# A change to a kernel

A Trainium2 kernel in raw Bass. Each change is traced through the code before it is run; then its result is given, and at the end why.

## The inputs

The reference program's inputs, by name, type and shape:

~~~text
L0_attn_x: float32 [4, 1024, 128]
L0_attn_w_qkv: float32 [384, 128]
L0_attn_b_qkv: float32 [384]
L0_attn_w_lepe: float32 [128, 1, 3]
L0_attn_b_lepe: float32 [128]
L0_ffn_g_shared: float32 [128]
L0_ffn_W1_s: float32 [2, 128, 512]
L0_ffn_b1_s: float32 [2, 512]
L0_ffn_W2_s: float32 [2, 512, 128]
L0_ffn_b2_s: float32 [2, 128]
L0_ffn_g_routed: float32 [128]
L0_ffn_W1_r: float32 [8, 128, 512]
L0_ffn_b1_r: float32 [8, 512]
L0_ffn_W2_r: float32 [8, 512, 128]
L0_ffn_b2_r: float32 [8, 128]
L0_ffn_centroids: float32 [128, 8]
~~~

## The kernel

This version passes the check below. Parts that the changes do not touch are left out, as marked.

~~~python
import concourse.bass as bass
from concourse import mybir
from contextlib import ExitStack
P = 128
C = 128
B, T = 4, 1024
NTOK = B * T
TILES = NTOK // P
BT = T // P
H, D = 16, 8
HG, J = 4, 4
GF = J * D
HID = 512
HT = HID // P
ES, ER = 2, 8
E = ES + ER
TOPK = 2
ROUTED = TOPK * NTOK // 512 + ER - 1
CH = 512
NCH = NTOK // CH
CT = CH // P
B1_AT, B2_AT = HID, HID + HT
W2_ROW = HID + HT + C
SCALE = float(D) ** -0.5
LN_EPS = 1e-5
RMS_EPS = 1.1920929e-07
F32 = mybir.dt.float32
F32R = mybir.dt.float32r
ALU = mybir.AluOpType
ACT = mybir.ActivationFunctionType
AX = mybir.AxisListType
def wait_apart(eng, sem, value, passed):
    eng.wait_ge(sem, value)
    eng.sem_inc(passed, 1)
class Chain:
    def __init__(self, eng, sem, base=0, passed=None):
        self.eng, self.sem, self.base, self.n, self.passed = eng, sem, base, 0, passed
    def did(self, ins):
        ins.then_inc(self.sem, 1)
        self.n += 1
        return ins
    def settle(self, apart=False):
        self.eng.wait_ge(self.sem, self.base + self.n)
        if apart:
            self.eng.sem_inc(self.passed, 1)
def prologue(nc, keep, ffn, io, psum):
    QT = BT
    STEPS = 6
    ZERO = ROUTED * C
    with ExitStack() as ctx:
        def sb(name, shape, dt=F32):
            return ctx.enter_context(nc.sbuf_tensor(name, shape, dt))
        def sem(name):
            return ctx.enter_context(nc.semaphore(name))
# ... lines 55 to 103 left out
        def _(sp):
            x_v = io["x"].rearrange("b (t p) c -> b p t c", p=P)
            for b in range(B):
                sp.dma_start(x_q[:, b, :, :], x_v[b, :, :, :]).then_inc(x_in[b], 16)
                if b == 0:
                    sp.dma_start(ident[:, :], io["ident"]).then_inc(const_in, 16)
                    sp.dma_start(gains[:, :], io["gains"]).then_inc(const_in, 16)
                    sp.dma_start(cent[:, :], io["cent"]).then_inc(const_in, 16)
                    sp.dma_start(ffn["rank"][:, :, :], io["rank"]).then_inc(const_in, 16)
            sp.dma_start(w1_in[:, :, :], io["w1"][:, 0:ES, :]).then_inc(w1_ld, 16)
            for k in ("before", "ones", "steps", "places"):
                sp.dma_start(ffn[k][:, :], io[k]).then_inc(count_in, 16)
            sp.dma_start(ffn["w2s"][:, :, :], io["w2"][:, 0:ES, :]).then_inc(ffn_in, 16)
            for k in ("wv", "cols", "gain_r"):
                sp.dma_start(ffn[k][:, :], io[k]).then_inc(ffn_in, 16)
            sp.wait_ge(zero_ok, 1)
            rows = ZERO // C
            blank = io["slots"].rearrange("(g p r) c -> g p (r c)", p=P, r=rows)
            for g in range(ROUTED * CH // (P * rows)):
                sp.dma_start(blank[g, :, :], zero[:, :]).then_inc(zero_st, 16)
            sp.wait_ge(zero_st, 16 * (ROUTED * CH // (P * rows)))
            sp.wait_ge(ffn_in, 64)
            sp.wait_ge(count_in, 64)
        @block.gpsimd
        def _(pool):
            nc.gpsimd.memset(zero[:, :], 0.0).then_inc(zero_ok, 1)
        @block.vector
        def _(dve):
            def batch(b):
                own_steps = Chain(dve, own, b * STEPS, passed)
                xb = x_q[:, b, :, :]
                dve.wait_ge(x_in[b], 16)
                for t in range(QT):
                    last = nc.vector.bn_stats(st[:, t, :], xb[:, t, :])
                own_steps.did(last)
                if b > 0:
                    low_parts(b - 1)
                own_steps.settle(apart=True)
                for t in range(QT):
                    last = nc.vector.bn_aggr(mv[:, t, :], st[:, t, :])
                own_steps.did(last)
                own_steps.settle()
                nc.vector.tensor_scalar(var_eps[:, :], mv[:, :, 1], LN_EPS, None, ALU.add).then_inc(var_ok, 1)
                dve.wait_ge(var_ok, b + 1)
                own_steps.did(nc.vector.reciprocal(rvar[:, :], var_eps[:, :]))
                own_steps.settle()
                own_steps.did(nc.vector.tensor_tensor(ms[:, :], mv[:, :, 1], rvar[:, :], ALU.mult))
                own_steps.settle()
                nc.vector.tensor_scalar(ms_eps[:, :], ms[:, :], RMS_EPS, None, ALU.add).then_inc(ms_ok, 1)
                dve.wait_ge(sd_ok, b + 1)
                own_steps.did(nc.vector.reciprocal(rstd[:, :], sd[:, :]))
                dve.wait_ge(rms_ok, b + 1)
                if b > 0:
                    dve.wait_ge(xr_ok, QT * b)
                own_steps.did(nc.vector.reciprocal(rrms[:, :], rms[:, :]))
                own_steps.settle()
                dve.sem_inc(rrms_ok, 1)
                for t in range(QT):
                    nc.vector.tensor_scalar(acc[:, b * QT + t, :], xb[:, t, :], mv[:, t, 0:1], rstd[:, t:t + 1],
                                            ALU.subtract, ALU.mult).then_inc(xn_ok, 1)
                assert own_steps.n == STEPS
            def low_parts(b):
                for h in range(2):
                    cols = slice(b * T + h * CH, b * T + (h + 1) * CH)
                    dve.wait_ge(xr_hi, 2 * b + h + 1)
                    nc.vector.scalar_tensor_tensor(ffn["xrl"][:, cols], tr_r[h][:, :], gains[:, 0:1],
                                                   ffn["xrh"][:, cols].bitcast(F32),
                                                   ALU.mult, ALU.subtract).then_inc(xrT_out, 1)
            dve.wait_ge(const_in, 16 * 4)
            for b in range(B):
                batch(b)
            for e in range(ES):
                dve.wait_ge(w1_hi, e + 1)
                nc.vector.tensor_tensor(ffn["w1l"][:, e, :], w1_in[:, e, :], ffn["w1h"][:, e, :].bitcast(F32),
                                        ALU.subtract).then_inc(w1_lo, 1)
            low_parts(B - 1)
        @block.scalar
        def _(act):
            act.wait_ge(const_in, 16 * 4)
            for b in range(B):
                act.wait_ge(var_ok, b + 1)
                nc.scalar.activation(sd[:, :], var_eps[:, :], ACT.Sqrt).then_inc(sd_ok, 1)
                act.wait_ge(ms_ok, b + 1)
                nc.scalar.activation(rms[:, :], ms_eps[:, :], ACT.Sqrt).then_inc(rms_ok, 1)
                act.wait_ge(rrms_ok, b + 1)
                for t in range(QT):
                    act.wait_ge(xn_ok, QT * b + t + 1)
                    nc.scalar.activation(xr_all[:, b * QT + t, :], acc[:, b * QT + t, :], ACT.Copy,
                                         scale=rrms[:, t:t + 1]).then_inc(xr_ok, 1)
                for h in range(2):
                    act.wait_ge(xnT_full, 2 * b + h + 1)
                    nc.scalar.activation(xnT[:, b * T + h * CH:b * T + (h + 1) * CH], tr_n[h][:, :],
                                         ACT.Copy).then_inc(xnT_out, 1)
                for h in range(2):
                    act.wait_ge(xrT_full, 2 * b + h + 1)
                    nc.scalar.activation(ffn["xrh"][:, b * T + h * CH:b * T + (h + 1) * CH], tr_r[h][:, :],
                                         ACT.Copy, scale=gains[:, 0:1]).then_inc(xr_hi, 1)
                if b == 1:
                    act.wait_ge(w1_ld, 16)
                    for e in range(ES):
                        nc.scalar.activation(ffn["w1h"][:, e, :], w1_in[:, e, :], ACT.Copy).then_inc(w1_hi, 1)
            act.wait_ge(logit_ok, 1)
            nc.scalar.activation(ffn["th"][:, :, :], logit[:, 0:TILES * ER].rearrange("p (t e) -> p t e", e=ER),
                                 ACT.Tanh, scale=0.5).then_inc(th_ok, 1)
            act.wait_ge(th_ok, 1)
        @block.tensor
        def _(pe):
            pe.wait_ge(const_in, 16 * 4)
            for b in range(B):
                for h in range(2):
                    pe.wait_ge(xn_ok, QT * b + 4 * (h + 1))
                    if b > 0:
                        pe.wait_ge(xnT_out, 2 * (b - 1) + h + 1)
                    for k in range(4):
                        last = nc.tensor.transpose(tr_n[h][:, k * P:(k + 1) * P], acc[:, b * QT + 4 * h + k, :],
                                                   ident[:, :])
                    last.then_inc(xnT_full, 1)
                for h in range(2):
                    pe.wait_ge(xr_ok, QT * b + 4 * (h + 1))
                    if b > 0:
                        pe.wait_ge(xrT_out, 2 * (b - 1) + h + 1)
                    for k in range(4):
                        last = nc.tensor.transpose(tr_r[h][:, k * P:(k + 1) * P], xr_all[:, b * QT + 4 * h + k, :],
                                                   ident[:, :])
                    last.then_inc(xrT_full, 1)
                pe.wait_ge(xnT_out, 2 * b + 2)
                for t in range(b * BT, (b + 1) * BT):
                    last = nc.tensor.matmul(logit[:, t * ER:(t + 1) * ER], xnT[:, t * P:(t + 1) * P], cent[:, :],
                                            start=True, stop=True)
            last.then_inc(logit_ok, 1)
def experts(nc, keep, ffn, io, psum):
    SHARED = NCH
    UNITS = SHARED + ROUTED
    LAG = 2
    HB = 4
    COUNT_AT, CONV_AT, TURN_AT = 4, 0, 5
    CONV_IN = {2: 0, 3: 1, 5: 2, 7: 3}
    SPARE, DEEP = 2, 3
    with ExitStack() as ctx:
        def sb(name, shape, dt=F32):
            return ctx.enter_context(nc.sbuf_tensor(name, shape, dt))
        def sem(name):
            return ctx.enter_context(nc.semaphore(name))
# ... lines 247 to 258 left out
        score = sb("score", [P, TILES, ER])
        left = sb("left", [P, TILES, ER])
        hit = sb("hit", [P, TILES, ER])
        pick = [sb(f"pick{i}", [P, TILES, ER]) for i in range(TOPK)]
        both = sb("both", [P, TILES, ER])
        part = sb("part", [P, TILES, ER])
        best = sb("best", [P, TILES])
        total = sb("total", [P, TILES])
        rtotal = sb("rtotal", [P, TILES])
# ... lines 268 to 277 left out
        slot = sb("slot", [P, TILES, ER])
# ... lines 279 to 290 left out
        moved_in = sem("f_moved_in")
# ... lines 292 to 313 left out
        def of(u):
            return ES * HT if u < SHARED else HT
        def hids_before(u):
            return ES * HT * min(u, SHARED) + HT * max(0, u - SHARED)
        def steps():
            return [(u, q) for u in range(UNITS) for q in range(of(u))]
        def next_at(u, q):
            return SHARED - 1 <= u < UNITS - 1 and q == (of(u) - 1 if u < SHARED else of(u) - 3)
        def batch_at(u, q, at):
            return CONV_IN.get(u) if q == at else None
        @block.sync
        def _(sp):
            x_v = io["slots"].rearrange("(k t p) c -> k p t c", p=P, t=CT)
            y_v = io["answers"].rearrange("(k t p) c -> k p t c", p=P, t=CT)
            e_now = [None] * DEEP
            def load_first(k):
                i = k % DEEP
                e_now[i] = sp.value_load(keep["expert"][0:1, k:k + 1], min_val=0, max_val=ER - 1)
                if k >= DEEP:
                    sp.wait_ge(x_lo_ok, k - DEEP + 1)
                    sp.wait_ge(w_lo_ok, k - DEEP + 1)
                sp.dma_start(w_raw[i][:, :], io["w1"][:, bass.ds(e_now[i] + ES, 1), :].rearrange("p a n -> p (a n)"))\
                  .then_inc(w1_in[i], 16)
                if k == 0:
                    sp.wait_ge(moved_in, 16 * TOPK * TILES)
                sp.dma_start(x_tok[i][:, :, :], x_v[k, :, :, :]).then_inc(x_in[i], 16)
            def load_second(k):
                i = k % DEEP
                if k >= DEEP:
                    sp.wait_ge(down_ok, hids_before(SHARED + k - DEEP + 1))
                    sp.wait_ge(y_out, SHARED + k - DEEP + 1)
                sp.dma_start(w_2[i][:, :], io["w2"][:, bass.ds(e_now[i] + ES, 1), :].rearrange("p a n -> p (a n)"))\
                  .then_inc(w2_in[i], 16)
            def store(k):
                sp.wait_ge(y_out, SHARED + k + 1)
                sp.dma_start(y_v[k, :, :, :], y_tok[k % SPARE][:, :, :]).then_inc(y_st[k % SPARE], 16)
            sp.wait_ge(listed, 1)
            for k in range(ROUTED + DEEP):
                if k < ROUTED:
                    load_first(k)
                if 1 <= k <= ROUTED:
                    load_second(k - 1)
                if k >= DEEP:
                    store(k - DEEP)
            for i in range(SPARE):
                sp.wait_ge(y_st[i], 16 * ((ROUTED + SPARE - 1 - i) // SPARE))
        @block.gpsimd
        def _(pool):
            pool.wait_ge(placed, 1)
            for t in range(TILES):
                for k in range(TOPK):
                    nc.gpsimd.indirect_dma_start(out=io["slots"], out_offset=bass.IndirectOffsetOnAxis(
                        ap=keep["slot"][:, k, t:t + 1], axis=0), in_=ffn["xr_all"][:, t, :], in_offset=None)\
                      .then_inc(moved_in, 16)
            pool.wait_ge(moved_in, 16 * TOPK * TILES)
        @block.tensor
        def _(pe):
            pe.sem_inc(passed, 1)
            def prepare(k):
                pe.wait_ge(x_in[k % DEEP], 16 * (k // DEEP + 1))
                if k == 0:
                    pe.wait_ge(turn_ok, 2 * B)
                elif k == 1:
                    pe.wait_ge(turn_ok, 2 * B)
                if k >= 2:
                    pe.wait_ge(x_lo_ok, k - 1)
                for t in range(CT):
                    last = nc.tensor.transpose(aux[k % 2][:, t * P:(t + 1) * P], x_tok[k % DEEP][:, t, :],
                                               ident[:, :])
                last.then_inc(aux_full, 1)
            def up(u, q):
                n = hids_before(u) + q
                bank = hid_ps[n % HB]
# ... lines 387 to 405 left out
            def down(u, q):
# ... lines 407 to 419 left out
                for t in range(CT):
                    last = nc.tensor.matmul(bank[:, t * P:(t + 1) * P], hidden[n % HB][:, t * P:(t + 1) * P], w2,
                                            start=q == 0 and t == 0, stop=q == of(u) - 1, skip_group_check=True)
                last.then_inc(down_ok, 1)
            def count():
                pe.wait_ge(both_ok, 1)
                flat = both[:, :, :].rearrange("p t e -> p (t e)")
                for i, lhs in enumerate(("before", "ones")):
                    nc.tensor.matmul(aux[i][:, 0:TILES * ER], ffn[lhs][:, :], flat, start=True, stop=True)\
                      .then_inc(rank_full, 1)
            def v_product(b):
                if b == 0:
                    pe.wait_ge(placed, 1)
                if b > 0:
                    pe.wait_ge(turn_ok, 2 * b)
                for h in range(2):
                    nc.tensor.matmul(aux[h][:, :], wv[:, :], xnT[:, b * T + h * CH:b * T + (h + 1) * CH],
                                     start=True, stop=True).then_inc(v_full, 1)
            def turn(b):
                pe.wait_ge(conv_ok, b + 1)
                pe.wait_ge(v_ok, 2 * b + 2)
                for h in range(2):
                    for t in range(CT):
                        last = nc.tensor.transpose(aux[h][:, t * P:(t + 1) * P],
                                                   lepe[:, (h * CT + t) * P:(h * CT + t + 1) * P], ident[:, :])
                    last.then_inc(turn_full, 1)
            order = steps()
            for i in range(len(order) + LAG):
# ... lines 448 to 461 left out
        def _(act):
            order = steps()
            def split(k):
                i = k % SPARE
                act.wait_ge(w1_in[k % DEEP], 16 * (k // DEEP + 1))
                if k >= SPARE:
                    act.wait_ge(hid_full, hids_before(SHARED + k - SPARE + 1))
                nc.scalar.activation(w_hi[i][:, :], w_raw[k % DEEP][:, :], ACT.Copy).then_inc(w_hi_ok, 1)
                act.wait_ge(aux_full, k + 1)
                nc.scalar.activation(x_hi[i][:, :], aux[k % 2][:, :], ACT.Copy,
                                     scale=ffn["gain_r"][:, 0:1]).then_inc(x_hi_ok, 1)
            for n, (u, q) in enumerate(order):
                if u < SHARED:
                    bias = ffn["w2s"][:, q // HT, B1_AT + q % HT:B1_AT + q % HT + 1]
                else:
                    k = u - SHARED
                    bias = w_2[k % DEEP][:, B1_AT + q:B1_AT + q + 1]
                    if q == 0:
                        act.wait_ge(w2_in[k % DEEP], 16 * (k // DEEP + 1))
                act.wait_ge(hid_full, n + 1)
                if n >= HB:
                    act.wait_ge(down_ok, n - HB + 1)
                nc.scalar.activation(hidden[n % HB][:, :], hid_ps[n % HB][:, :], ACT.Gelu, bias=bias)\
                  .then_inc(gelu_ok, 1)
                if batch_at(u, q, CONV_AT + 1) is not None:
                    b = CONV_IN[u]
                    for h in range(2):
                        act.wait_ge(v_full, 2 * b + h + 1)
                        if b > 0:
                            act.wait_ge(conv_ok, b)
                        nc.scalar.activation(v_pad[:, 1 + h * CH:1 + (h + 1) * CH], aux[h][:, :],
                                             ACT.Identity, bias=cols[:, 4:5]).then_inc(v_ok, 1)
                if next_at(u, q):
                    split(u + 1 - SHARED)
        @block.vector
        def _(dve):
            nc.vector.memset(nil[:, :], 0.0).then_inc(ready, 1)
            dve.wait_ge(ready, 1)
            def over_experts(m):
                return m.rearrange("p (t a) -> p t a", a=1).broadcast_to([P, TILES, ER])
            r = Chain(dve, route)
            def step(ins):
                r.did(ins)
                r.settle()
                return ins
            step(nc.vector.tensor_scalar(score[:, :, :], ffn["th"][:, :, :], 0.5, 0.5, ALU.mult, ALU.add))
            for k in range(TOPK):
                src = score if k == 0 else left
                step(nc.vector.reduce_max(best[:, :], src[:, :, :], axis=AX.X))
                step(nc.vector.tensor_tensor(hit[:, :, :], src[:, :, :], over_experts(best[:, :]), ALU.is_ge))
                step(nc.vector.tensor_tensor(hit[:, :, :], hit[:, :, :], ffn["rank"][:, :, :], ALU.mult))
                step(nc.vector.reduce_max(best[:, :], hit[:, :, :], axis=AX.X))
                step(nc.vector.tensor_tensor(pick[k][:, :, :], hit[:, :, :], over_experts(best[:, :]), ALU.is_equal))
                if k == 0:
                    step(nc.vector.scalar_tensor_tensor(left[:, :, :], pick[0][:, :, :], -4.0, score[:, :, :],
                                                        ALU.mult, ALU.add))
            nc.vector.tensor_tensor(both[:, :, :], pick[0][:, :, :], pick[1][:, :, :], ALU.add).then_inc(both_ok, 1)
            step(nc.vector.reduce_sum(total[:, :], score[:, :, :], axis=AX.X))
            step(nc.vector.reciprocal(rtotal[:, :], total[:, :]))
            for k in range(TOPK):
                step(nc.vector.tensor_tensor(part[:, :, :], pick[k][:, :, :], score[:, :, :], ALU.mult))
                step(nc.vector.reduce_sum(best[:, :], part[:, :, :], axis=AX.X))
                step(nc.vector.tensor_tensor(keep["gate"][:, k, :], best[:, :], rtotal[:, :], ALU.mult))
            dve.wait_ge(rank_full, 2)
            by_expert = "p (t e) -> p e t"
            step(nc.vector.tensor_copy(of_tile[:, :, :], aux[1][:, 0:TILES * ER].rearrange(by_expert, e=ER)))
            step(nc.vector.tensor_tensor_scan(running[:, :, :].rearrange("p e t -> p (e t)"),
                                              of_tile[:, :, :].rearrange("p e t -> p (e t)"),
                                              nil[:, :], 0.0, ALU.add, ALU.add))
            step(nc.vector.tensor_copy(upto[:, :], running[:, :, TILES - 1]))
            r.did(nc.vector.tensor_copy(count[:, 0:1], upto[:, 0:1]))
            step(nc.vector.tensor_tensor(count[:, 1:ER], upto[:, 1:ER], upto[:, 0:ER - 1], ALU.subtract))
            step(nc.vector.tensor_tensor(over[:, :, :],
                                         count[:, :].rearrange("p (e a) -> p e a", a=1).broadcast_to([P, ER, BT]),
                                         ffn["steps"][:, :].rearrange("p (a j) -> p a j", a=1).broadcast_to([P, ER, BT]),
                                         ALU.is_gt))
            step(nc.vector.reduce_sum(blocks[:, :], over[:, :, :], axis=AX.X))
            step(nc.vector.tensor_tensor_scan(blocks_upto[:, :], blocks[:, :], nil[:, 0:ER], 0.0, ALU.add, ALU.add))
            step(nc.vector.tensor_tensor(past[:, :, :],
                                         ffn["places"][:, :].rearrange("p (k a) -> p k a", a=1)
                                         .broadcast_to([P, ROUTED, ER]),
                                         blocks_upto[:, :].rearrange("p (a e) -> p a e", a=1)
                                         .broadcast_to([P, ROUTED, ER]),
                                         ALU.is_ge))
            step(nc.vector.reduce_sum(which[:, :], past[:, :, :], axis=AX.X))
            step(nc.vector.tensor_scalar(keep["expert"][:, :], which[:, :], float(ER - 1), None, ALU.min))
            dve.sem_inc(listed, 1)
            step(nc.vector.tensor_tensor(moved[:, :], blocks_upto[:, :], blocks[:, :], ALU.subtract))
            step(nc.vector.scalar_tensor_tensor(moved[:, :], moved[:, :], float(CH), upto[:, :],
                                                ALU.mult, ALU.subtract))
            step(nc.vector.tensor_tensor(moved[:, :], moved[:, :], count[:, :], ALU.add))
            step(nc.vector.tensor_tensor(running[:, :, :], running[:, :, :], of_tile[:, :, :], ALU.subtract))
            step(nc.vector.tensor_tensor(running[:, :, :], running[:, :, :],
                                         moved[:, :].rearrange("p (e a) -> p e a", a=1)
                                         .broadcast_to([P, ER, TILES]), ALU.add))
            step(nc.vector.tensor_tensor(slot[:, :, :],
                                         aux[0][:, 0:TILES * ER].rearrange("p (t e) -> p t e", e=ER),
                                         running[:, :, :].rearrange("p e t -> p t e"), ALU.add))
            for k in range(TOPK):
                step(nc.vector.tensor_tensor(part[:, :, :], slot[:, :, :], pick[k][:, :, :], ALU.mult))
                step(nc.vector.reduce_sum(slot_f[k][:, :], part[:, :, :], axis=AX.X))
                step(nc.vector.tensor_copy(keep["slot"][:, k, :], slot_f[k][:, :]))
            dve.sem_inc(placed, 1)
            nc.vector.memset(v_pad[:, 0:1], 0.0)
            nc.vector.memset(v_pad[:, T + 1:T + 2], 0.0).then_inc(ready, 1)
            nc.vector.tensor_tensor(b2_sum[:, :], ffn["w2s"][:, 0, B2_AT:W2_ROW], ffn["w2s"][:, 1, B2_AT:W2_ROW], ALU.add).then_inc(ready, 1)
            dve.wait_ge(ready, 3)
            def over_tiles(m):
                return m.rearrange("p (a c) -> p a c", a=1).broadcast_to([P, CT, C])
            def output(u):
                dve.wait_ge(down_ok, hids_before(u + 1))
                y = y_ps[u % 2][:, :].rearrange("p (t c) -> p t c", c=C)
                if u < SHARED:
                    rows = acc[:, u * CT:(u + 1) * CT, :]
                    nc.vector.tensor_tensor(rows, y, rows, ALU.add).then_inc(y_out, 1)
                    dve.wait_ge(y_out, u + 1)
                    nc.vector.tensor_tensor(rows, rows, over_tiles(b2_sum[:, :]), ALU.add).then_inc(ready, 1)
                else:
                    k = u - SHARED
                    if k >= SPARE:
                        dve.wait_ge(y_st[k % SPARE], 16 * (k // SPARE))
                    dve.wait_ge(w2_in[k % DEEP], 16 * (k // DEEP + 1))
                    nc.vector.tensor_tensor(y_tok[k % SPARE][:, :, :], y, over_tiles(w_2[k % DEEP][:, B2_AT:W2_ROW]),
                                            ALU.add).then_inc(y_out, 1)
            def split(k):
                i = k % SPARE
                dve.wait_ge(w_hi_ok, k + 1)
                nc.vector.tensor_tensor(w_lo[i][:, :], w_raw[k % DEEP][:, :], w_hi[i][:, :].bitcast(F32),
                                        ALU.subtract).then_inc(w_lo_ok, 1)
                dve.wait_ge(x_hi_ok, k + 1)
                nc.vector.scalar_tensor_tensor(x_lo[i][:, :], aux[k % 2][:, :], ffn["gain_r"][:, 0:1],
                                               x_hi[i][:, :].bitcast(F32),
                                               ALU.mult, ALU.subtract).then_inc(x_lo_ok, 1)
            def convolve(b):
                dve.wait_ge(v_ok, 2 * b + 2)
# ... lines 597 to 605 left out
                nc.vector.scalar_tensor_tensor(lepe[:, :], v_pad[:, 2:T + 2], cols[:, 2:3], lepe[:, :],
                                               ALU.mult, ALU.add).then_inc(conv_ok, 1)
            def take_turned(b):
                for h in range(2):
                    dve.wait_ge(turn_full, 2 * b + h + 1)
                    nc.vector.tensor_copy(lep[:, b * BT + h * CT:b * BT + (h + 1) * CT, :],
                                          aux[h][:, :].rearrange("p (t c) -> p t c", c=C)).then_inc(turn_ok, 1)
# ... lines 613 to 623 left out
def attention(nc, keep, io, psum):
    N = B * HG
    KT = T // P
    QH = T // CH
    SLOTS = QH * KT * J
    GROUPS = QH * KT
    HALVES = 2 * KT * J
    SB, MB = 3, 3
    W = 3 * GF
    ROWS = 32
    HI0, SECOND, THIRD, SHIFT = 0, D, 2 * D, 3 * D
    ROUNDS = 10
    LEAD = 45
    FRONT_STEPS, POOL_OUT = 12, 1
    POOL_STEPS = FRONT_STEPS + QH * POOL_OUT
    AT_SHIFT1, AT_QKV, AT_K, AT_Q, AT_SHIFT0, AT_LAST_OUT = 23, (13, 17), (3, 5), (9, 11), 54, 7
    GATHER_AT, ADD_AT, TANH_AT = 0, 8, 28
    with ExitStack() as ctx:
        def sb(name, shape, dt=F32):
            return ctx.enter_context(nc.sbuf_tensor(name, shape, dt))
        def sem(name):
            return ctx.enter_context(nc.semaphore(name))
# ... lines 646 to 670 left out
        picked = [sb(f"picked{i}", [P, KT, C]) for i in range(TOPK)]
# ... lines 672 to 709 left out
        picked_in = sem("a_picked_in")
# ... lines 711 to 718 left out
        def items(eng, body):
            for n in range(-2, N + 1):
                body(n, n % 2)
        def batch_of(n):
            return n // HG if 0 <= n < N and n % HG == 0 else None
        def has(n):
            if type(n) is not int:
                return True, True, True
            return 0 <= n < N, 0 <= n + 1 < N, n + 2 < N
        def after(n):
            return type(n) is not int or 1 <= n <= N
# ... lines 730 to 766 left out
        def turn(par, k):
            return k + 1 + (par == 0 and k < 2)
        def lone(n, s):
            return s - (SLOTS - LEAD) if type(n) is int and n == N - 1 and s >= SLOTS - LEAD else None
        def score_bank(n, par, s):
            if lone(n, s) is not None and lone(n, s) % (SB + MB) < MB:
                return m_ps[lone(n, s) % (SB + MB)]
            return s_ps[(s + par) % SB]
        def ahead(n, par, s):
            a, m, f = has(n)
            if s < SLOTS - LEAD:
                return (n, par, s + LEAD) if a else None
            return (n + 1, 1 - par, s + LEAD - SLOTS) if m else None
        def rounds_before(n):
            if type(n) is int and n < 1:
                return sum(len(schedule(i)) for i in range(-2, n))
            if type(n) is not int or n <= N - 2:
                return rounds_before(0) + ROUNDS * n - 1
            return rounds_before(n - 1) + len(schedule(n - 1))
        def round_bank(n, r):
            return psum[r] if r < len(psum) else shared_ps
        def schedule(n):
# ... lines 789 to 802 left out
            return [(*r, i) for i, r in enumerate(sorted(out, key=lambda r: r[0]))]
        def at(n, slot):
            return [(kind, part, rounds_before(n) + i) for s, kind, part, i in schedule(n) if s == slot]
        @block.sync
        def _(sp):
            for dst, src in ((w_all, "wqkv"), (bias, "bqkv"), (cosine, "cosine"), (sine, "sine")):
                sp.dma_start(dst[:, :, :], io[src]).then_inc(w_in if dst is w_all else const_in, 16)
            x_v = io["x"].rearrange("b (t p) c -> b p t c", p=P)
            out_v = io["out"].rearrange("b (h t p) (g f) -> p b g h t f", p=P, t=CT, f=GF)
            def body(n, par):
                a, m, f = has(n)
                b = batch_of(n + 1)
                if b is not None:
                    if b > 0:
                        sp.wait_ge(silu_ok, b)
                    sp.dma_start(x_b[:, :, :], x_v[b, :, :, :]).then_inc(x_b_in, 16)
                if m:
                    wait_apart(sp, raw_ok, 4 * (n + 1) + 4, passed)
                    if after(n):
                        sp.wait_ge(s_full, SLOTS * n)
                        sp.wait_ge(max_full, HALVES * n)
                    if n < 1:
                        sp.wait_ge(mask_ok, 2 * (n + 2))
                    for j in range(J):
                        rows = slice(j * ROWS, j * ROWS + SHIFT)
                        sp.dma_start(q_mask[1 - par][rows, j, :].bitcast(F32),
                                     q_raw[1 - par][rows, :].bitcast(F32)).then_inc(qmask_in[1 - par], 16)
                    for j in range(J):
                        sp.dma_start(k_mask[1 - par][j * ROWS:(j + 1) * ROWS, j, :].bitcast(F32),
                                     k_raw[1 - par][j * ROWS:(j + 1) * ROWS, :].bitcast(F32)).then_inc(kmask_in[1 - par], 16)
                if after(n):
                    store(n - 1, 1)
                if a:
                    place_shift(n, par, 1)
                    store(n, 0)
                if m:
                    place_shift(n + 1, 1 - par, 0)
            def place_shift(m, par, h):
                wait_apart(sp, shift_t_ok, 2 * m + h + 1, passed)
                sp.wait_ge(qmask_in[par], 16 * J * (m // 2 + 1))
                for j in range(J):
                    rows = slice(j * ROWS + SHIFT, j * ROWS + SHIFT + 2)
                    src = shift_t[h][j * 2 * CT:(j + 1) * 2 * CT, :].bitcast(F32)
                    sp.dma_start(q_raw[par][rows, h * CH:(h + 1) * CH].bitcast(F32),
                                 src).then_inc(shift_in[h], 16)
            def store(n, h):
                wait_apart(sp, res_ok, 2 * n + h + 1 + 2, passed)
                dst = out_v[:, bass.ds(n // HG, 1), bass.ds(n % HG, 1), h, :, :]
                sp.dma_start(dst.rearrange("p b g t f -> p (b g t) f"), result[h][:, :, :]).then_inc(res_st[h], 16)
            items(sp, body)
            for h in range(2):
                sp.wait_ge(res_st[h], 16 * (N + 1))
        @block.gpsimd
        def _(pool):
            pool.sem_inc(res_ok, 2)
            for i in range(2):
                pool.sem_inc(res_st[i], 16)
            for i in range(2):
                nc.gpsimd.memset(v_st[i][:, :, :, D:D + 1], 1.0).then_inc(v_pad_ok, 1)
                nc.gpsimd.memset(v_st[i][:, :, :, D + 1:ROWS], 0.0).then_inc(v_pad_ok, 1)
            for mask in (q_mask[0], k_mask[0]):
                nc.gpsimd.memset(mask[:, :, :].bitcast(F32), 0.0).then_inc(mask_ok, 1)
            pool.wait_ge(const_in, 48)
            def values(m, par):
                if not (type(m) is int and m < 2):
                    pool.wait_ge(pv_ok, GROUPS * (m - 1) + 2)
                wait_apart(pool, front_ok, 3 * m + 1, passed)
                nc.gpsimd.tensor_copy(v_st[par][:, :, :, 0:D].rearrange("p t j d -> p (t j) d"),
                                      v_raw[par][:, :, :, :].rearrange("p t j d -> p (t j) d")).then_inc(v_st_ok, 1)
            def gather(b):
                if b > 0:
                    pool.wait_ge(added, KT * TOPK * b)
                for k in range(TOPK):
                    for t in range(KT):
                        nc.gpsimd.indirect_dma_start(out=picked[k][:, t, :], out_offset=None, in_=io["answers"],
                                                     in_offset=bass.IndirectOffsetOnAxis(
                                                         ap=keep["slot"][:, k, b * KT + t:b * KT + t + 1], axis=0))\
                          .then_inc(picked_in, 16)
            def silu(b):
                ts = slice(b * KT, (b + 1) * KT)
                own = Chain(pool, silu_own, 3 * b)
                pool.wait_ge(tanh_ok, b + 1)
                own.did(nc.gpsimd.tensor_scalar(tanh_b[:, :, :], tanh_b[:, :, :], 0.5, 0.5, ALU.mult, ALU.add))
                own.settle()
                own.did(nc.gpsimd.tensor_tensor(acc[:, ts, :], acc[:, ts, :], tanh_b[:, :, :], ALU.mult))
                own.settle()
                own.did(nc.gpsimd.tensor_tensor(lep[:, ts, :], lep[:, ts, :], acc[:, ts, :], ALU.mult))
                own.settle()
                pool.wait_ge(x_b_in, 16 * (b + 1))
                nc.gpsimd.tensor_tensor(lep[:, ts, :], lep[:, ts, :], x_b[:, :, :], ALU.add).then_inc(silu_ok, 1)
                pool.wait_ge(silu_ok, b + 1)
            def combine(n, par, h, base):
                own = Chain(pool, pool_own, base, passed)
                pool.wait_ge(attn_ok, 2 * n + h + 1)
                if not (type(n) is int and n == 0):
                    pool.wait_ge(res_st[h], 16 * (n + 1))
                a_v = attn[h][:, :, :, :].rearrange("p t j d -> p t (j d)")
                ts = slice((n // HG) * KT + h * CT, (n // HG) * KT + (h + 1) * CT)
                fs = slice((n % HG) * GF, (n % HG + 1) * GF)
                gate = acc[:, ts, fs]
                own.did(nc.gpsimd.tensor_tensor(result[h][:, :, :], a_v, gate, ALU.mult))
                own.settle()
                nc.gpsimd.tensor_tensor(result[h][:, :, :], result[h][:, :, :],
                                        lep[:, ts, fs], ALU.add).then_inc(res_ok, 1)
            def own_front(n):
                return has(n)[2] and not (type(n) is int and n == -2)
            def steps_of(n):
                a, m, f = has(n)
                return POOL_OUT * (after(n) + a) + FRONT_STEPS * own_front(n)
            def steps_before(n):
                if type(n) is int and n < 1:
                    return sum(steps_of(i) for i in range(-2, n))
                if type(n) is not int or n <= N - 2:
                    return steps_before(0) + POOL_STEPS * n - POOL_OUT
                return steps_before(n - 1) + steps_of(n - 1)
            def body(n, par):
                a, m, f = has(n)
                base = steps_before(n)
                if type(n) is int and n == -1:
                    for mask in (q_mask[1], k_mask[1]):
                        nc.gpsimd.memset(mask[:, :, :].bitcast(F32), 0.0).then_inc(mask_ok, 1)
                if after(n):
                    combine(n - 1, 1 - par, 1, base)
                    base = base + POOL_OUT
                if own_front(n):
                    front(pool, nc.gpsimd, n + 2, par, Chain(pool, pool_own, base, passed))
                    base = base + FRONT_STEPS
                if m:
                    values(n + 1, 1 - par)
                if batch_of(n) is not None:
                    silu(batch_of(n))
                if batch_of(n + 1) is not None:
                    gather(batch_of(n + 1))
                if a:
                    combine(n, par, 0, base)
                    base = base + POOL_OUT
            items(pool, body)
        @block.tensor
        def _(pe):
            pe.wait_ge(stage_ok, 5)
            pe.wait_ge(v_pad_ok, 4)
            pe.sem_inc(pv_ok, 2)
            def score(n, par, s):
                qh, kt, j = s // (KT * J), s // J % KT, s % J
                if s == 0:
                    pe.wait_ge(kmask_in[par], 16 * J * (n // 2 + 1))
                if s in (0, SLOTS // 2):
                    pe.wait_ge(shift_in[qh], 16 * J * (n + 1))
                if lone(n, s) is None:
                    pe.wait_ge(exp_ok, SLOTS * n + turn(par, s))
                elif lone(n, s) < MB:
                    pe.wait_ge(max_ok, HALVES * (n + 3) + MB)
                else:
# ... lines 956 to 958 left out
            def weigh(n, par, g):
                kt = g % KT
                if g == 0:
                    pe.wait_ge(v_st_ok, n + 1)
                if kt == 0:
                    pe.wait_ge(pv_out, QH * n + g // KT + 1)
                pe.wait_ge(exp_ok, SLOTS * n + J * (g + 1) + SB)
                for j in range(J):
                    last = nc.tensor.matmul(pv_ps[j * ROWS:(j + 1) * ROWS, :], v_st[par][:, kt, j, :],
                                            prob[g % 2][:, j, :], start=kt == 0, stop=kt == KT - 1)
                last.then_inc(pv_ok, 1)
            def maxima(m, par, k):
                qt, j, kh = k // 2 // J, k // 2 % J, k % 2
                if k == 0:
                    pe.wait_ge(qmask_in[par], 16 * J * (m // 2 + 1))
                    pe.wait_ge(raw_ok, 4 * (m + 1))
                pe.wait_ge(max_ok, HALVES * (m + 2) + turn(par, k))
                nc.tensor.matmul(m_ps[(k + par) % MB][:, :], q_mask[par][:, j, qt * P:(qt + 1) * P],
                                 k_raw[par][:, kh * CH:(kh + 1) * CH], start=True, stop=True).then_inc(max_full, 1)
            def rounds(n, par, slot):
                for kind, part, r in at(n, slot):
                    bank = round_bank(n, r)
# ... lines 981 to 984 left out
                    if kind == "shift":
                        pe.wait_ge(shift_ok, 2 * (n + (part == 0)) + part + 1)
                    if kind == "out":
                        pe.wait_ge(pv_out, QH * (n - part) + part + 1 + 1)
                    if r >= len(psum):
                        pe.wait_ge(round_free, r + 1)
# ... lines 991 to 995 left out
                    for t in range(CT):
# ... lines 997 to 1007 left out
                        last = nc.tensor.matmul(dst, st[:, tile, heads, :].rearrange("p j r -> p (j r)"),
                                                ident_r[:, :], start=True, stop=True)
                    last.then_inc(round_full, 1)
            def body(n, par):
                a, m, f = has(n)
                for s in range(SLOTS):
                    if a:
                        score(n, par, s)
                    if ahead(n, par, s):
                        maxima(*ahead(n, par, s))
                    if a and s % J == 2 and s > J:
                        weigh(n, par, s // J - 1)
                    if s == 2 and after(n):
                        weigh(n - 1, 1 - par, GROUPS - 1)
                    rounds(n, par, s)
            items(pe, body)
        @block.scalar
        def _(act):
            act.sem_inc(exp_ok, SB)
            def soften(n, par, s):
                qh, kt, j = s // (KT * J), s // J % KT, s % J
                if j == 0:
                    act.wait_ge(pv_ok, GROUPS * n + s // J + 1)
                act.wait_ge(s_full, SLOTS * n + s + 1)
                nc.scalar.activation(prob[s // J % 2][:, j, :], score_bank(n, par, s)[:, :], ACT.Exp, scale=SCALE)\
                  .then_inc(exp_ok, 1)
            def rounds(n, par, slot):
                for kind, part, r in at(n, slot):
                    bank = round_bank(n, r)
                    if kind == "qkv" and part == 1:
                        act.wait_ge(pre_ok, 2 * (n + 3))
                        if not (type(n) is int and n < -1):
                            act.wait_ge(front_ok, 3 * (n + 2))
                        nc.scalar.activation(expd[:, :, :], pre[:, :, 0:2 * GF], ACT.Exp).then_inc(exp_f_ok, 1)
                    if kind == "shift":
                        m = n + (part == 0)
                        act.wait_ge(round_full, r + 1)
                        if not (type(m) is int and m == 0):
                            act.wait_ge(shift_in[part], 16 * J * m)
                        nc.scalar.activation(shift_t[part][:, :], bank[0:J * 2 * CT, 0:P], ACT.Copy).then_inc(shift_t_ok, 1)
                        act.wait_ge(shift_t_ok, 2 * m + part + 1)
                        act.sem_inc(round_free, 1)
                    if kind in ("k", "q"):
                        act.wait_ge(round_full, r + 1)
                        if kind == "k" and after(n):
                            act.wait_ge(max_full, HALVES * n)
                            act.wait_ge(kmask_in[1 - par], 16 * J * ((n + 1) // 2))
                        if kind == "q" and after(n):
                            act.wait_ge(s_full, SLOTS * n)
                            act.wait_ge(qmask_in[1 - par], 16 * J * ((n + 1) // 2))
                        nc.scalar.activation({"k": k_raw, "q": q_raw}[kind][1 - par][:, part * CH:(part + 1) * CH],
                                             bank[:, :], ACT.Copy).then_inc(raw_ok, 1)
                        act.wait_ge(raw_ok, 4 * (n + 1) + 2 * (kind == "q") + part + 1)
                        act.sem_inc(round_free, 1)
            def body(n, par):
                a, m, f = has(n)
                for s in range(SLOTS):
                    if a:
                        soften(n, par, s)
                    if s == TANH_AT and batch_of(n) is not None:
                        b = batch_of(n)
                        act.wait_ge(added, KT * TOPK * (b + 1))
                        if b > 0:
                            act.wait_ge(silu_ok, b)
                        nc.scalar.activation(tanh_b[:, :, :], acc[:, b * KT:(b + 1) * KT, :], ACT.Tanh,
                                             scale=0.5).then_inc(tanh_ok, 1)
                    rounds(n, par, s)
            items(act, body)
        @block.vector
        def _(dve):
# ... lines 1078 to 1086 left out
            def largest(m, par, k):
# ... lines 1088 to 1092 left out
                if (k + 1) % (HALVES // 2) == 0:
# ... lines 1094 to 1105 left out
                    nc.vector.tensor_tensor(lo, whole, hi.bitcast(F32), ALU.subtract).then_inc(shift_ok, 1)
            def rounds(n, par, slot):
                for kind, part, r in at(n, slot):
                    bank = round_bank(n, r)
                    if kind == "qkv":
# ... lines 1111 to 1115 left out
                        nc.vector.tensor_tensor(pre[:, part * CT:(part + 1) * CT, :],
                                                bank[:, 0:CT * W].rearrange("p (t w) -> p t w", w=W),
                                                wide, ALU.add).then_inc(pre_ok, 1)
                        dve.wait_ge(pre_ok, 2 * f + part + 1)
                        dve.sem_inc(round_free, 1)
                    if kind == "out":
                        dve.wait_ge(round_full, r + 1)
                        v = bank[:, :].rearrange("p (t j r) -> p t j r", t=CT, r=ROWS)
                        nc.vector.reciprocal(r_sum[:, :, :, :], v[:, :, :, D:D + 1]).then_inc(rsum_ok, 1)
                        item = n - part
                        dve.wait_ge(rsum_ok, 2 * item + part + 1)
                        dve.wait_ge(res_ok, 2 * (item - 1) + part + 1 + 2)
                        nc.vector.tensor_tensor(attn[part][:, :, :, :], v[:, :, :, 0:D],
                                                r_sum[:, :, :, :].broadcast_to([P, CT, J, D]),
                                                ALU.mult).then_inc(attn_ok, 1)
                        dve.wait_ge(attn_ok, 2 * item + part + 1)
                        dve.sem_inc(round_free, 1)
            def add_picked(b, i):
                k, t = i // KT, i % KT
                if i == 0:
                    dve.wait_ge(picked_in, 16 * KT * TOPK * (b + 1))
                if i == KT:
                    dve.wait_ge(added, KT * TOPK * b + KT)
                tile = b * KT + t
                nc.vector.scalar_tensor_tensor(acc[:, tile, :], picked[k][:, t, :], keep["gate"][:, k, tile:tile + 1],
                                               acc[:, tile, :], ALU.mult, ALU.add).then_inc(added, 1)
            def take_values(n, h):
                dve.wait_ge(pv_ok, GROUPS * n + (h + 1) * KT + 2)
                nc.vector.tensor_copy(pv_sb[:, :], pv_ps[:, :]).then_inc(pv_out, 1)
# ... lines 1145 to 1159 left out
def build(nc, io):
    with ExitStack() as ctx:
        keep = {
            "ident": ctx.enter_context(nc.sbuf_tensor("ident", [P, P], F32)),
            "xnT": ctx.enter_context(nc.sbuf_tensor("xnT", [P, NTOK], F32)),
            "acc": ctx.enter_context(nc.sbuf_tensor("acc", [P, TILES, C], F32)),
            "lep": ctx.enter_context(nc.sbuf_tensor("lep", [P, TILES, C], F32)),
            "gate": ctx.enter_context(nc.sbuf_tensor("gate", [P, TOPK, TILES], F32)),
            "slot": ctx.enter_context(nc.sbuf_tensor("slot_i", [P, TOPK, TILES], mybir.dt.uint32)),
            "expert": ctx.enter_context(nc.sbuf_tensor("expert", [P, ROUTED], mybir.dt.int32)),
        }
        io["slots"] = nc.dram_tensor("slots", [ROUTED * CH, C], F32).ap()
        io["answers"] = nc.dram_tensor("answers", [ROUTED * CH, C], F32).ap()
        with ExitStack() as c2:
            psum = [c2.enter_context(nc.psum_tensor(f"ps{i}", [P, 512], F32)) for i in range(8)]
            ffn = {k: c2.enter_context(nc.sbuf_tensor(k, [P, NTOK], F32R)) for k in ("xrh", "xrl")}
            ffn |= {k: c2.enter_context(nc.sbuf_tensor(k, [P, ES, HID], F32R)) for k in ("w1h", "w1l")}
# ... lines 1177 to 1179 left out
            ffn |= {k: c2.enter_context(nc.sbuf_tensor(k, [P, *n], F32)) for k, n in small.items()}
            prologue(nc, keep, ffn, io, psum)
            experts(nc, keep, ffn, io, psum)
        with ExitStack() as c3:
            psum = [c3.enter_context(nc.psum_tensor(f"pa{i}", [P, 512], F32)) for i in range(8)]
            attention(nc, keep, io, psum)
def kernel(**inputs):
# ... lines 1187 to 1192 left out
    def lay(x):
        return np.ascontiguousarray(x)
# ... lines 1195 to 1201 left out
    def table(f):
        return lay(f(ang).astype(np.float32).reshape(BT, P, D // 2).transpose(1, 0, 2))
# ... lines 1204 to 1227 left out
    io = {k: nc.dram_tensor(f"in_{k}", v.shape, mybir.dt.from_np(v.dtype), kind="ExternalInput").ap()
          for k, v in arrays.items()}
    io["out"] = nc.dram_tensor("out", (B, T, C), F32, kind="ExternalOutput").ap()
# ... lines 1231 to 1234 left out
~~~

## The check

Each version is built for the chip and then run in the instruction-level simulator with its race detector on. The run must end, and the outputs must be finite and agree with the reference within bounds. A version can fail by a data race, a semaphore race, a deadlock, NaN or inf, wrong values, a read of memory that it has not written, or a refusal by the build. The simulator fills memory that was never written with NaN and refuses most reads of bytes that still belong to an earlier tile.

## Change 1, to the kernel above

~~~diff
--- before.py
+++ after.py
@@ -365,6 +365,8 @@
                     nc.gpsimd.indirect_dma_start(out=io["slots"], out_offset=bass.IndirectOffsetOnAxis(
                         ap=keep["slot"][:, k, t:t + 1], axis=0), in_=ffn["xr_all"][:, t, :], in_offset=None)\
                       .then_inc(moved_in, 16)
+                if t % 2 == 1:
+                    pool.wait_ge(moved_in, 16 * TOPK * (t + 1))
             pool.wait_ge(moved_in, 16 * TOPK * TILES)
         @block.tensor
         def _(pe):
@@ -516,12 +518,6 @@
                     step(nc.vector.scalar_tensor_tensor(left[:, :, :], pick[0][:, :, :], -4.0, score[:, :, :],
                                                         ALU.mult, ALU.add))
             nc.vector.tensor_tensor(both[:, :, :], pick[0][:, :, :], pick[1][:, :, :], ALU.add).then_inc(both_ok, 1)
-            step(nc.vector.reduce_sum(total[:, :], score[:, :, :], axis=AX.X))
-            step(nc.vector.reciprocal(rtotal[:, :], total[:, :]))
-            for k in range(TOPK):
-                step(nc.vector.tensor_tensor(part[:, :, :], pick[k][:, :, :], score[:, :, :], ALU.mult))
-                step(nc.vector.reduce_sum(best[:, :], part[:, :, :], axis=AX.X))
-                step(nc.vector.tensor_tensor(keep["gate"][:, k, :], best[:, :], rtotal[:, :], ALU.mult))
             dve.wait_ge(rank_full, 2)
             by_expert = "p (t e) -> p e t"
             step(nc.vector.tensor_copy(of_tile[:, :, :], aux[1][:, 0:TILES * ER].rearrange(by_expert, e=ER)))
@@ -562,6 +558,12 @@
                 step(nc.vector.reduce_sum(slot_f[k][:, :], part[:, :, :], axis=AX.X))
                 step(nc.vector.tensor_copy(keep["slot"][:, k, :], slot_f[k][:, :]))
             dve.sem_inc(placed, 1)
+            step(nc.vector.reduce_sum(total[:, :], score[:, :, :], axis=AX.X))
+            step(nc.vector.reciprocal(rtotal[:, :], total[:, :]))
+            for k in range(TOPK):
+                step(nc.vector.tensor_tensor(part[:, :, :], pick[k][:, :, :], score[:, :, :], ALU.mult))
+                step(nc.vector.reduce_sum(best[:, :], part[:, :, :], axis=AX.X))
+                step(nc.vector.tensor_tensor(keep["gate"][:, k, :], best[:, :], rtotal[:, :], ALU.mult))
             nc.vector.memset(v_pad[:, 0:1], 0.0)
             nc.vector.memset(v_pad[:, T + 1:T + 2], 0.0).then_inc(ready, 1)
             nc.vector.tensor_tensor(b2_sum[:, :], ffn["w2s"][:, 0, B2_AT:W2_ROW], ffn["w2s"][:, 1, B2_AT:W2_ROW], ALU.add).then_inc(ready, 1)
@@ -869,15 +871,23 @@
                 wait_apart(pool, front_ok, 3 * m + 1, passed)
                 nc.gpsimd.tensor_copy(v_st[par][:, :, :, 0:D].rearrange("p t j d -> p (t j) d"),
                                       v_raw[par][:, :, :, :].rearrange("p t j d -> p (t j) d")).then_inc(v_st_ok, 1)
-            def gather(b):
+            def gather(b, first, last):
                 if b > 0:
                     pool.wait_ge(added, KT * TOPK * b)
-                for k in range(TOPK):
-                    for t in range(KT):
-                        nc.gpsimd.indirect_dma_start(out=picked[k][:, t, :], out_offset=None, in_=io["answers"],
-                                                     in_offset=bass.IndirectOffsetOnAxis(
-                                                         ap=keep["slot"][:, k, b * KT + t:b * KT + t + 1], axis=0))\
-                          .then_inc(picked_in, 16)
+                for i in range(first, last):
+                    k, t = i // KT, i % KT
+                    nc.gpsimd.indirect_dma_start(out=picked[k][:, t, :], out_offset=None, in_=io["answers"],
+                                                 in_offset=bass.IndirectOffsetOnAxis(
+                                                     ap=keep["slot"][:, k, b * KT + t:b * KT + t + 1], axis=0))\
+                      .then_inc(picked_in, 16)
+                    if i % 2 == 1:
+                        pool.wait_ge(picked_in, 16 * (KT * TOPK * b + i + 1))
+            def gathers(n):
+                if n == -1:
+                    gather(0, 0, KT * TOPK)
+                elif n > 0 and n % HG > 0 and n // HG + 1 < B:
+                    cuts = (0, 6, 10, KT * TOPK)
+                    gather(n // HG + 1, cuts[n % HG - 1], cuts[n % HG])
             def silu(b):
                 ts = slice(b * KT, (b + 1) * KT)
                 own = Chain(pool, silu_own, 3 * b)
@@ -931,8 +941,7 @@
                     values(n + 1, 1 - par)
                 if batch_of(n) is not None:
                     silu(batch_of(n))
-                if batch_of(n + 1) is not None:
-                    gather(batch_of(n + 1))
+                gathers(n)
                 if a:
                     combine(n, par, 0, base)
                     base = base + POOL_OUT
~~~

### Trace

1. Hunks in order.
 - Experts, GpSimd block: a `wait_ge` on `moved_in` is added after every odd `t` of the scatter into `io["slots"]`.
 - Experts, vector block: the eight gate `step`s (`total`, `rtotal`, `part`, `best`, `keep["gate"]`) leave their place after `both`.
 - Experts, vector block: the same eight steps enter after `dve.sem_inc(placed, 1)`.
 - Attention, GpSimd block: `gather(b)` becomes `gather(b, first, last)` over `i`, with a `picked_in` wait after every odd `i`. A new `gathers(n)` cuts each batch into pieces 0..6, 6..10, 10..16.
 - Attention, GpSimd `body`: `gather(batch_of(n + 1))` becomes `gathers(n)`.
 No tile, bank or semaphore is added.

2. Scatter waits. Each `t` issues two DMAs, each adding 16 to `moved_in`. At t=1 four have been issued, and the wait is `16 * 2 * 2` = 64. At t=15 it is 512 with 32 issued; at t=31 it is 1024 with 64 issued, equal to the final wait. Every threshold equals the full sum of everything issued so far, so no later DMA can supply part of it. The Trainium skill on DMA says only the full increment means that all data landed, and warns about two DMAs in flight sharing a semaphore when a wait covers just the first. Here each wait covers both. SP's wait, `16 * TOPK * TILES` = 1024, is unchanged, and nothing else is printed as incrementing `moved_in`.

3. Can those GpSimd waits hang? The DMAs read `keep["slot"]` and `ffn["xr_all"]`. `placed` precedes the loop and comes after the last settled copy into `keep["slot"]`; `xr_all` comes from the prologue. No compute engine must act for an issued DMA to land. The added waits only slow issue.

4. Gate steps removed from the earlier place. After `both` (`.then_inc(both_ok, 1)`) the next line is now `dve.wait_ge(rank_full, 2)`. Did the removed settles protect anything that follows? They covered `total`, `rtotal`, `part`, `best` and `gate`; `both` is not counted by the chain, and no later vector instruction here touches it. The following reads are `aux[1]` and `aux[0]`, which PE fills after `both_ok` and announces with `rank_full`. `of_tile`, `running`, `upto`, `count` and `blocks` are separate names. In the printed lines none of them reads `gate`, `total` or `part` before `part` is rewritten.

5. Gate steps at the new place: are the inputs still intact? `score` is written once, before the TOPK loop. `pick[0]` and `pick[1]` are written in that loop and only read by `both` and by the slot loop. The slot loop writes `slot_f`, `keep["slot"]` and `part`. So `reduce_sum(total, score)` and `pick[k] * score` give the old values.
 `part` was last read by `reduce_sum(slot_f[1], part)`, issued through `step`, which waits for it. Its new write is therefore ordered. `best` was last read by the second `is_equal`, also settled. All eight new steps go through `step`, so each read waits for the preceding write, which matters because the Trainium skill says the vector engine's drain does not make a same-engine read-after-write safe.

6. Chain counts. `settle` waits for `self.base + self.n`, and `n` grows per `did`, so moving eight entries changes intermediate values but keeps each threshold equal to the increments issued. The one lone `r.did(count[:, 0:1])` is covered by the next `step`. No printed line on another engine waits on `route`.

7. `placed` now precedes the gate steps. What does it release? GpSimd starts the scatter, which reads `keep["slot"]`; the gate steps do not write that. PE's `v_product(0)` overwrites `aux[0]` and `aux[1]`. The last vector reads of these are the copy to `of_tile` and the add into `slot`, both settled before `placed`, while the moved steps touch only SBUF. No bank conflict arises.
 ACT may then write `v_pad[:, 1:T + 1]` while the vector engine is still before its memsets of columns 0 and T+1. Those ranges are disjoint, and the vector engine waits `ready` 3 before it can reach `convolve`.

8. Could the delayed `v_pad` memsets or `b2_sum` deadlock PE? The moved steps wait only on their own chain, so the vector engine reaches the outputs as before in total work. `gate` is read in `add_picked`, in the later attention part on the same engine, after its step was waited for. That closes the vector hunks.

9. `gathers(n)` by hand. `items` runs plain integers -2 to 16; HG=4, B=4, KT=8, so a batch is 16 gathers.
 - n=-1: `gather(0, 0, 16)`.
 - n=1, 2, 3: batch 1, ranges 0..6, 6..10, 10..16.
 - n=5, 6, 7: batch 2; n=9, 10, 11: batch 3.
 - n=13, 14, 15: `n // HG + 1` = 4, nothing. n=0, 4, 8, 12, 16 have remainder 0; n=-2 matches neither branch.
 Each batch is issued completely and once. `cuts` indices stay within 0..3. `i // KT` and `i % KT` give the old (k, t) order.

10. New `picked_in` waits. Batch 0, i=1: 16*2 = 32 with two issued. Batch 1, n=1, i=5: 16*(16+6) = 352 with 22 issued. n=2 ends at i=9: 416 with 26 issued. n=3 ends at i=15: 512 with 32 issued. Batch 3 ends at 1024. All pieces end on an odd `i`, so none leaves an unwaited tail. The vector wait `16 * KT * TOPK * (b + 1)` is 256, 512, 768, 1024, reachable only when the whole batch has landed, since the next batch has not begun (step 11).

11. Batch 1 now starts at n=1 rather than n=3. May it overwrite `picked` while batch 0 is still being added? `gather` first executes `pool.wait_ge(added, KT * TOPK * b)`: 16 for b=1, which needs every `add_picked(0, i)` complete. The same guard is 32 at n=5 and 48 at n=9.
 Could the earlier wait hang? `silu(0)` at n=0 on the same engine waited `tanh_ok` 1, and ACT issues that Tanh only after `added` 16. `silu(1)` at n=4 likewise needs 32 before n=5. So each guard is already satisfied on arrival, even though the vector `body` is left out.

12. Does GpSimd's stall inside `body` close a cycle? The gathers read `io["answers"]`, stored in the experts part, where SP waits `y_st`, and `keep["slot"]`, no longer written. They finish by themselves. At n=3 the last piece still precedes `combine(3, 0)`, where the old gather stood, and batch 1 is needed first in item 4. At n=-1 the call also follows `values(0)` and precedes item 0. `base` and the `pool_own` chains are unaffected because gathers are not counted.

13. Operands. The indirect DMAs keep their shapes, offset APs and engine; no new operand or space is introduced. `last` is a local integer parameter that shadows nothing used in `gather`.

14. Weighing: no fault was found. The riskiest new access is the earlier write of `picked` at n=1, 5 and 9, closed by `pool.wait_ge(added, KT * TOPK * b)`. Next is the reuse of `part` and `best` by the moved gate steps, closed by `r.settle()` in `step`. The left-out vector body is the remaining uncertainty, but the unchanged ACT wait on `added` bounds it. The forecast is a pass.

Verdict before the run: it passes the check (chance of passing: 92 in 100).

### Result

The version passed the check. It also gave the right result on a Trainium2 chip.

## Why change 1 passed

A near version deadlocked:

~~~text
DeadlockException: Deadlock detected!
simulate(): machine quiescent with 18 timeline(s) still parked — deadlock:
  core 0 I-11936: parked on SemWait { wait: SyncWait { sync_type: semaphore, id: 169, ant_name: Some("a_round_full"), wait_mode: sem_ge_imm, wait_value: Some(10), wait_reg: None }, receive_overhead_ns: 8 }
  core 0 I-14948: parked on SemWait { wait: SyncWait { sync_type: semaphore, id: 180, ant_name: Some("a_max_full"), wait_mode: sem_ge_imm, wait_value: Some(50), wait_reg: None }, receive_overhead_ns: 7 }
[cut]
~~~

From that version to this one:

~~~diff
--- before.py
+++ after.py
@@ -886,5 +886,5 @@
                 if n == -1:
                     gather(0, 0, KT * TOPK)
-                elif n % HG > 0 and n // HG + 1 < B:
+                elif n > 0 and n % HG > 0 and n // HG + 1 < B:
                     cuts = (0, 6, 10, KT * TOPK)
                     gather(n // HG + 1, cuts[n % HG - 1], cuts[n % HG])
~~~

The place most easily broken is the piecewise `gather`: its wait, `16 * (KT * TOPK * b + i + 1)`, counts every gather of the batch up to `i`, so it can be met only if the pieces begin at `i` = 0 and run in order. `items` starts at n = -2. In Python, `-2 % HG` is 2 and `-2 // HG + 1` is 0, so without `n > 0` the second branch calls `gather(0, 6, 10)`.

There, b = 0 skips the `added` guard. Gathers 6 and 7 are issued, worth 32 on `picked_in`, and at i = 7 GpSimd waits for 16 * 8 = 128. The earlier gathers come at n = -1, behind that wait on the same engine. GpSimd stops for ever.

The near version's message shows other engines parked on `a_round_full` 10 and `a_max_full` 50. Its visible part omits GpSimd; those waits are likely downstream of its stall. The added `n > 0` is the only difference, and the run then ends.

With it, n = -1 issues 0..16 of batch 0, and n = 1, 2, 3 issue 0..6, 6..10, 10..16 of batch 1, where waits end at 352, 416 and 512. The deciding rule, that an engine's wait for increments that only it issues must be reachable from those already issued, comes from the code.

The trace in hindsight. The forecast was right. Step 9 decided it, with "n=-2 matches neither branch", and step 10 showed each threshold equal to what has been issued. Step 9 did not work out that `-2 % 4` is 2, so that `n > 0` alone keeps that trip out; the near run shows its weight. Two steps hold a slip that changed nothing: step 1 says that `gathers(n)` cuts each batch, but batch 0 goes out whole at n = -1, as step 9 has it; step 5 says that `pick[0]` is only read by `both` and the slot loop, but the settled step that writes `left` reads it too. Step 12's "batch 1 is needed first in item 4" rests on the left-out vector `body`, as does where the adds fall in step 11; the pass settles that the order there is sound enough to end with right values, on the chip too.

To carry over. When one batch of DMAs is cut into pieces by a loop index with cumulative semaphore waits, evaluate the piece selector for every trip, including negative prologue indices under Python's `%` and `//`, and check that each wait of the issuing engine is no more than the increments it has already issued.
